# Attention phase of the raw Bass macaron kernel: PE, ScalarE and VectorE work per tile reordered so the next tile's transpose runs earlier

A Trainium2 kernel in raw Bass, reviewed for correctness before it was run.

## The reference

~~~python
import numpy as np
import jax
import jax.numpy as jnp
def _softmax(x, axis=-1):
    return jax.nn.softmax(x, axis=axis)
def _gelu(x):
    return jax.nn.gelu(x, approximate=True)
def _silu(x):
    return jax.nn.silu(x)
def _sigmoid(x):
    return jax.nn.sigmoid(x)
def _layernorm(x, axis=-1, eps=1e-05):
    m = jnp.mean(x, axis=axis, keepdims=True)
    v = jnp.var(x, axis=axis, keepdims=True)
    return (x - m) / jnp.sqrt(v + eps)
def _scatter_add(tgt, idx, src, axis=0):
    return tgt.at[idx].add(src)
def _segment_sum(src, seg, n):
    return jax.ops.segment_sum(src, seg, n)
kernel_name = 'mk_macaron_d1_jaxref_r8_f735e7'
def setup_inputs(seed: int=0):
    np.random.seed(seed)
    _w = jnp.asarray
    def _L0_attn_setup():
        import jax, jax.numpy as jnp
        import numpy as np
        D_MODEL = 128
        N_HEADS = 16
        D_HEAD = D_MODEL // N_HEADS
        EPS = 1e-06
        B, N = (1, 256)
        def _phi(x):
            return jax.nn.elu(x) + 1.0
        def _split_heads(y, b, n):
            return y.reshape(b, n, N_HEADS, D_HEAD).transpose(0, 2, 1, 3)
        key = jax.random.key(seed)
        ks = jax.random.split(key, 10)
        s = 1.0 / np.sqrt(D_MODEL)
        return {'x': jax.random.normal(ks[0], (B, N, D_MODEL), dtype=jnp.float32), 'mask': jnp.tril(jnp.ones((N, N), dtype=bool)), 'Wq': jax.random.normal(ks[1], (D_MODEL, D_MODEL), dtype=jnp.float32) * s, 'bq': jax.random.normal(ks[2], (D_MODEL,), dtype=jnp.float32) * s, 'Wk': jax.random.normal(ks[3], (D_MODEL, D_MODEL), dtype=jnp.float32) * s, 'bk': jax.random.normal(ks[4], (D_MODEL,), dtype=jnp.float32) * s, 'Wv': jax.random.normal(ks[5], (D_MODEL, D_MODEL), dtype=jnp.float32) * s, 'bv': jax.random.normal(ks[6], (D_MODEL,), dtype=jnp.float32) * s, 'Wo': jax.random.normal(ks[7], (D_MODEL, D_MODEL), dtype=jnp.float32) * s, 'bo': jax.random.normal(ks[8], (D_MODEL,), dtype=jnp.float32) * s}
    _L0_attn_in = _L0_attn_setup()
    def _L0_ffn_setup():
        import jax, jax.numpy as jnp
        import numpy as np
        NUM_EXPERTS = 8
        TOP_K = 2
        B, S, D, DF = (4, 256, 128, 512)
        key = jax.random.key(seed)
        ks = jax.random.split(key, 5)
        scale_in = 1.0 / np.sqrt(D)
        scale_ff = 1.0 / np.sqrt(DF)
        return {'x': jax.random.normal(ks[0], (B, S, D), dtype=jnp.float32), 'Wg': jax.random.normal(ks[1], (D, NUM_EXPERTS), dtype=jnp.float32) * scale_in, 'W1': jax.random.normal(ks[2], (NUM_EXPERTS, D, DF), dtype=jnp.float32) * scale_in, 'b1': jnp.zeros((NUM_EXPERTS, DF), dtype=jnp.float32), 'W2': jax.random.normal(ks[3], (NUM_EXPERTS, DF, D), dtype=jnp.float32) * scale_ff, 'b2': jnp.zeros((NUM_EXPERTS, D), dtype=jnp.float32)}
    _L0_ffn_in = _L0_ffn_setup()
    _d = {'L0_attn_x': _L0_attn_in['x'], 'L0_attn_mask': _L0_attn_in['mask'], 'L0_attn_Wq': _L0_attn_in['Wq'], 'L0_attn_bq': _L0_attn_in['bq'], 'L0_attn_Wk': _L0_attn_in['Wk'], 'L0_attn_bk': _L0_attn_in['bk'], 'L0_attn_Wv': _L0_attn_in['Wv'], 'L0_attn_bv': _L0_attn_in['bv'], 'L0_attn_Wo': _L0_attn_in['Wo'], 'L0_attn_bo': _L0_attn_in['bo'], 'L0_ffn_Wg': _L0_ffn_in['Wg'], 'L0_ffn_W1': _L0_ffn_in['W1'], 'L0_ffn_b1': _L0_ffn_in['b1'], 'L0_ffn_W2': _L0_ffn_in['W2'], 'L0_ffn_b2': _L0_ffn_in['b2']}
    _x0 = _d['L0_attn_x']
    _d['L0_attn_x'] = jax.random.normal(jax.random.fold_in(jax.random.key(seed), 1), (1, 2048, 128), dtype=_x0.dtype)
    del _x0
    return _d
def reference(L0_attn_x, L0_attn_mask, L0_attn_Wq, L0_attn_bq, L0_attn_Wk, L0_attn_bk, L0_attn_Wv, L0_attn_bv, L0_attn_Wo, L0_attn_bo, L0_ffn_Wg, L0_ffn_W1, L0_ffn_b1, L0_ffn_W2, L0_ffn_b2):
    def _L0_attn_ref(x, mask, Wq, bq, Wk, bk, Wv, bv, Wo, bo):
        import jax, jax.numpy as jnp
        import numpy as np
        D_MODEL = 128
        N_HEADS = 16
        D_HEAD = D_MODEL // N_HEADS
        EPS = 1e-06
        B, N = (1, 256)
        def _phi(x):
            return jax.nn.elu(x) + 1.0
        def _split_heads(y, b, n):
            return y.reshape(b, n, N_HEADS, D_HEAD).transpose(0, 2, 1, 3)
        b, n, _ = x.shape
        q = _phi(_split_heads(x @ Wq.T + bq, b, n))
        k = _phi(_split_heads(x @ Wk.T + bk, b, n))
        v = _split_heads(x @ Wv.T + bv, b, n)
        kv = jnp.einsum('bhnd,bhne->bhnde', k, v)
        kv_prefix = jnp.cumsum(kv, axis=2)
        k_prefix = jnp.cumsum(k, axis=2)
        numer = jnp.einsum('bhnd,bhnde->bhne', q, kv_prefix)
        denom = jnp.einsum('bhnd,bhnd->bhn', q, k_prefix)[..., None]
        out_heads = numer / (denom + EPS)
        merged = out_heads.transpose(0, 2, 1, 3).reshape(b, n, D_MODEL)
        return merged @ Wo.T + bo
    def _L0_ffn_ref(x, Wg, W1, b1, W2, b2):
        import jax, jax.numpy as jnp
        import numpy as np
        NUM_EXPERTS = 8
        TOP_K = 2
        B, S, D, DF = (4, 256, 128, 512)
        gate_logits = jnp.einsum('bsd,de->bse', x, Wg)
        top_w, top_i = jax.lax.top_k(gate_logits, TOP_K)
        top_w = jax.nn.softmax(top_w.astype(jnp.float32), axis=-1).astype(x.dtype)
        onehot = jax.nn.one_hot(top_i, NUM_EXPERTS, dtype=x.dtype)
        w_per_expert = jnp.einsum('bske,bsk->bse', onehot, top_w)
        results = jnp.zeros_like(x)
        for i in range(NUM_EXPERTS):
            h = jax.nn.gelu(jnp.einsum('bsd,df->bsf', x, W1[i]) + b1[i])
            out_i = jnp.einsum('bsf,fd->bsd', h, W2[i]) + b2[i]
            results = results + w_per_expert[..., i:i + 1] * out_i
        return results
    x = L0_attn_x
    x = x + 0.5 * _L0_ffn_ref(_layernorm(x, axis=-1), L0_ffn_Wg, L0_ffn_W1, L0_ffn_b1, L0_ffn_W2, L0_ffn_b2)
    x = x + _L0_attn_ref(_layernorm(x, axis=-1), L0_attn_mask, L0_attn_Wq, L0_attn_bq, L0_attn_Wk, L0_attn_bk, L0_attn_Wv, L0_attn_bv, L0_attn_Wo, L0_attn_bo)
    x = x + 0.5 * _L0_ffn_ref(_layernorm(x, axis=-1), L0_ffn_Wg, L0_ffn_W1, L0_ffn_b1, L0_ffn_W2, L0_ffn_b2)
    return x
_drawn_inputs = setup_inputs
def setup_inputs(seed=0):
    import zlib
    import numpy as np
    out = dict(_drawn_inputs(seed))
    spreads = {'L0_ffn_b1': (0.0, 0.1), 'L0_ffn_b2': (0.0, 0.1)}
    factors = {'L0_attn_bq': 22.089, 'L0_attn_bk': 26.072, 'L0_attn_Wq': 3.116}
    for name, (base, spread) in spreads.items():
        noise = np.random.default_rng([zlib.crc32(name.encode()), seed]).standard_normal(out[name].shape)
        drawn = base * np.exp(spread * noise) if base else spread * noise
        out[name] = jnp.asarray(drawn.astype(out[name].dtype))
    for name, factor in factors.items():
        out[name] = (out[name] * factor).astype(out[name].dtype)
    return out
~~~

## The kernel before

This version passed the check below.

Parts that the change does not touch are left out, as marked.

~~~python
from contextlib import ExitStack
import concourse.bass as bass
from concourse import mybir
F32 = mybir.dt.float32
F32R = mybir.dt.float32r
BF16 = mybir.dt.bfloat16
I32 = mybir.dt.int32
U32 = mybir.dt.uint32
ALU = mybir.AluOpType
ACT = mybir.ActivationFunctionType
AX = mybir.AxisListType
P = 128
RING = 3
def at_least(eng, sem, value):
    if isinstance(value, int) and value <= 0:
        return
    eng.wait_ge(sem, value)
def macaron_kernel(nc, x_d, Wq, bq, Wk, bk, Wv, bv, Wo, bo, Wg, W1b, W2, b2, out_d):
    T, D = x_d.shape[1], x_d.shape[2]
    E, DF = W2.shape[0], W2.shape[1]
    H, DH = 16, D // 16
    NT = T // P
    FC = DF // P
    TOPK = 2
    NS = (TOPK * T + E * (P - 1)) // P
    QD = 3 * D
    VE = DH + 1
    PAD = 2 * TOPK * T
    LN_EPS, ATT_EPS = 1e-5, 1e-6
    CH = 4
    NC = NT // CH
    HOTS = ((0, 8), (8, 16), (16, 20))
    ACT_Q, POOL_Q = 20, 30
    assert D == P and NS % RING == 0 and T & (T - 1) == 0
    with ExitStack() as ctx:
        def sb(name, shape, dt=F32):
            return ctx.enter_context(nc.sbuf_tensor(name, shape, dt))
        def sem(name):
            return ctx.enter_context(nc.semaphore(name))
        banks = ctx.enter_context(nc.psum_tensor("banks", [P, 8, 512], F32))
# ... lines 41 to 150 left out
        xn_rows = [nc.dram_tensor(f"xn_rows{f}", [T, D], F32).ap() for f in range(2)]
        y_rows = [nc.dram_tensor(f"y_rows{f}", [TOPK * T, D], F32).ap() for f in range(2)]
# ... lines 153 to 189 left out
        GATE_A = (NT // 2, NT - CH)
        def logit_bank(f, late): return banks[:, 0, 0:NT * E] if late else (banks[:, 4, QD:QD + NT * E] if f else banks[:, 6, 0:NT * E])
        before_bank = banks[:, 7, 0:NT * E]
        count_bank = banks[:, 1, 0:E]
# ... lines 194 to 269 left out
        def _(pool):
# ... lines 271 to 274 left out
            g.memset(before[:, :, :], 1.0).then_inc(const_step, 1)
            g.memset(head_mask[:, :, :], 1.0).then_inc(const_step, 1)
            pool.wait_ge(const_step, 5)
            g.affine_select(out=ident[:, :], in_=ident[:, :], compare_op=ALU.not_equal, fill=1.0, base=0,
# ... lines 279 to 310 left out
            pool.wait_ge(const_step, 14)
            g.memset(vx[:, :, :, :], 1.0).then_inc(consts, 1)
            g.memset(state[:, :], 0.0).then_inc(consts, 1)
            pool.wait_ge(b2_in, 16 * NT)
            g.tensor_tensor(b2_blk[:, :, :], b2_rep[:, :].unsqueeze(1).to_broadcast([P, NT, P]),
                            tile_mask[:, :].unsqueeze(2).to_broadcast([P, NT, P]), ALU.mult).then_inc(b2_blk_ready, 1)
            def ffn_moves(f):
                pool.wait_ge(hi_ready, f + 1)
                KT = TOPK * NT
                g.tensor_tensor(hi_val[:, :, 1, :], hi_hot[:, :, :],
                                pair_no[:, :].unsqueeze(2).to_broadcast([P, KT, NS]), ALU.mult).then_inc(pair_ready, 1)
                for q in range(POOL_Q, KT):
                    g.tensor_scalar(lo_hot[:, q, :], lane_no[:, :], lo_f[:, q:q + 1], None,
# ... lines 324 to 346 left out
            def add_first(f):
                for t in range(0, NT, 2):
# ... lines 349 to 351 left out
                    g.tensor_tensor(y_back[:, 0, t:t + 2, :], y_back[:, 0, t:t + 2, :], x[:, t:t + 2, :],
                                    ALU.add).then_inc(x_first, 1)
                    if f == 0 and t == 2 * CH:
                        reciprocal_root(0, 0, CH)
            ffn_moves(0)
            add_first(0)
            def outer(i, r):
                pool.wait_ge(phi_sb, i + 1)
                pool.wait_ge(v_sb, i + 1)
                at_least(pool, prefix_ps, i - 1)
                k4 = qk[:, r, P:2 * P].rearrange("p (h d) -> p h d", h=H).unsqueeze(1).to_broadcast([P, DH, H, DH])
                v4 = vx[:, r, 0:DH, :].unsqueeze(3).to_broadcast([P, DH, H, DH])
                o4 = kv[:, r, :, :].rearrange("p e (h d) -> p e h d", h=H)
                g.tensor_tensor(o4, k4, v4, ALU.mult).then_inc(kv_sb, 1)
            def ln3_moments(j):
                pool.wait_ge(stats_ready, j * 2 + (NT + 2))
# ... lines 368 to 370 left out
                pool.wait_ge(ln3_step, j * 7 + 2)
                g.tensor_tensor(halves[:, :, :], halves[:, :, :], scales[:, :, :], ALU.mult).then_inc(ln3_step, 1)
                g.tensor_tensor(quarter_apart[:, :], apart[:, :], quarter[:, :], ALU.mult).then_inc(ln3_step, 1)
                pool.wait_ge(ln3_step, j * 7 + 4)
                g.tensor_tensor(apart[:, :], apart[:, :], quarter_apart[:, :], ALU.mult).then_inc(ln3_step, 1)
                g.tensor_tensor(var_2[:, :], halves[:, :, 1], eps_2[:, :], ALU.add).then_inc(ln3_step, 1)
                pool.wait_ge(ln3_step, j * 7 + 6)
# ... lines 378 to 380 left out
                pool.wait_ge(ln3_root, j + 1)
                g.tensor_tensor(shift_3[:, cols], halves[:, :, 0], rstd_3[:, cols], ALU.mult).then_inc(ln3_ready, 1)
            outer(0, 0)
            reciprocal_root(1, CH, NT)
# ... lines 385 to 396 left out
        def _(act):
            s = nc.scalar
            def ffn(f):
# ... lines 400 to 422 left out
                def rows(i, r):
                    act.wait_ge(xg_ps, base + i + 1)
                    at_least(act, h_ps, base + i - RING + 1)
                    s.copy(xgT[:, r, :], xg_bank).then_inc(xg_sb, 1)
                def step(i, r, lead=True):
                    if lead:
                        rows(i + 2, (r + 2) % RING)
                    act.wait_ge(h_biased, base + i + 1)
# ... lines 431 to 439 left out
                for r in range(RING):
                    step(NS - RING + r, r, lead=(r + 2 < RING))
                if f == 0:
                    s.activation(warm[:, :], gap[:, 0:1], ACT.Exp)
                act.wait_ge(w_allT_ps, f + 1)
                s.copy(w_allT[:, :], w_allT_bank).then_inc(w_allT_sb, 1)
                for t in range(NT):
                    if t % CH == 0:
                        act.wait_ge(y_loaded[t // CH], 16 * TOPK * (f + 1))
                    s.activation(y_back[:, 0, t, :], y_back[:, 0, t, :], ACT.Copy,
                                 scale=half_w[:, 0, t:t + 1]).then_inc(y0_weighted, 1)
            ffn(0)
            def norm_3(j, r):
                t = 2 * j + r
                act.wait_ge(ln3_ready, j + 1)
                if not (isinstance(j, int) and j == 0):
                    act.wait_ge(xnT_ps, t + (NC - 1))
                    act.wait_ge(xn_stored, t * 16 + 16 * (NC - 1))
                s.activation(xn_ring[:, r, :], x[:, bass.ds(t, 1), :].rearrange("p a d -> p (a d)"), ACT.Identity,
                             bias=shift_3[:, bass.ds(t, 1)], scale=rstd_3[:, bass.ds(t, 1)]).then_inc(xn_ready, 1)
            def turned_3(j, r, bank):
                act.wait_ge(xnT_ps, 2 * j + r + (NC + 1))
                s.copy(xnT[:, r * P:(r + 1) * P], bank).then_inc(xnT_sb, 1)
            def norm(i, r):
                if isinstance(i, int) and i == CH:
                    act.wait_ge(shift_ready, 2)
                at_least(act, xa_ps, i - 1)
                s.activation(xa[:, r, :], x[:, bass.ds(i, 1), :].rearrange("p a d -> p (a d)"), ACT.Identity,
                             bias=shift[:, bass.ds(i, 1)], scale=rstd[:, bass.ds(i, 1)]).then_inc(xa_sb, 1)
            def pre(i, r, gate=None):
                act.wait_ge(xa_ps, i + 1)
                if gate is not None:
                    turned_3(gate, r, xn_bank)
                at_least(act, qkv_ps, i - 1)
                s.copy(xaT[:, r, :], xa_bank).then_inc(xaT_sb, 1)
                act.wait_ge(qkv_ps, i + 1)
                at_least(act, exp_sb, i - 1)
                s.activation(neg[:, r, :], qkv_bank[:, 0:2 * P], ACT.Relu, scale=-1.0).then_inc(neg_sb, 1)
                at_least(act, kv_sb, i - 1)
                at_least(act, state_ps, i - 1)
                s.copy(vx[:, r, 0:DH, :], qkv_bank[:, 2 * P:QD].rearrange("p (h d) -> p d h", h=H)).then_inc(v_sb, 1)
                act.wait_ge(neg_sb, i + 1)
                at_least(act, phi_sb, i - 1)
                s.activation(expo[:, r, :], neg[:, r, :], ACT.Exp, scale=-1.0).then_inc(exp_sb, 1)
            def post(i, r):
                act.wait_ge(m_ps, i + 1)
                at_least(act, proj_ps, i - 1)
                s.copy(mT[:, r, :], m_bank).then_inc(mT_sb, 1)
            act.wait_ge(consts, 14)
            act.wait_ge(shift_ready, 1)
            norm(0, 0)
            norm(1, 1)
            pre(0, 0)
            pre(1, 1)
            norm(2, 0)
            def attn(j, r, lead=True, last_norm=False):
                i = 2 * j + r
                known = isinstance(j, int)
                act.wait_ge(qT_ps, i + 1)
                at_least(act, inter_ps, i - 1)
                s.copy(qT[:, r, :], qT_bank).then_inc(qT_sb, 1)
                if not (known and i == 0):
                    post(i - 1, 1 - r)
                gate = None if known and j < 2 else j - 2
                if lead:
                    pre(i + 2, r, gate)
                else:
                    turned_3(gate, r, xn_bank)
                if not (known and i + 3 >= NT):
                    norm(i + 3, 1 - r)
                if not (known and i < 3):
                    norm_3(j - 2 + r, 1 - r)
            for j in range(2):
                for r in range(2):
                    attn(j, r)
            with act.Fori(2, NT // 2 - 2) as j:
                for r in range(2):
                    attn(j, r)
            for i in range(NT - 4, NT):
                attn(i // 2, i % 2, lead=(i < NT - 2))
            norm_3(NT // 2 - 2, 1)
            for r in range(2):
                turned_3(NT // 2 - 2, r, xn_tail_bank(r))
            post(NT - 1, (NT - 1) % 2)
            for r in range(2):
                norm_3(NT // 2 - 1, r)
            for r in range(2):
                turned_3(NT // 2 - 1, r, xn_tail_bank(2 + r))
            ffn(1)
        @block.vector
        def _(dve):
            v = nc.vector
            steps = [0]
            def link(ins):
                steps[0] += 1
                ins.then_inc(dve_step, 1)
                dve.wait_ge(dve_step, steps[0])
            def variance(a, b, done):
# ... lines 538 to 541 left out
                link(v.tensor_tensor(m_dif[:, a:b], me, mo, ALU.subtract))
                v.tensor_scalar(mean[:, a:b], m_sum[:, a:b], 0.5, None, ALU.mult).then_inc(dve_step, 1)
                steps[0] += 1
                link(v.scalar_tensor_tensor(out=v_dif[:, a:b], in0=m_dif[:, a:b], scalar=0.25, in1=m_dif[:, a:b],
                                            op0=ALU.mult, op1=ALU.mult))
                link(v.scalar_tensor_tensor(out=v_dif[:, a:b], in0=v_sum[:, a:b], scalar=1.0 / D, in1=v_dif[:, a:b],
                                            op0=ALU.mult, op1=ALU.add))
                v.tensor_scalar(var[:, a:b], v_dif[:, a:b], LN_EPS, None, ALU.add).then_inc(done, 1)
            def attention_shift(k, a, b):
                dve.wait_ge(att_rstd, k + 1)
                v.scalar_tensor_tensor(out=shift[:, a:b], in0=mean[:, a:b], scalar=-1.0, in1=rstd[:, a:b],
                                       op0=ALU.mult, op1=ALU.mult).then_inc(shift_ready, 1)
            def gate_and_route(f):
                if f == 0:
                    dve.wait_ge(consts, 14)
                for late, (a, b) in enumerate(((0, GATE_A[f]), (GATE_A[f], NT))):
# ... lines 558 to 569 left out
                    link(v.tensor_reduce(rank[:, a:b, :], beats[:, a:b, :, :], AX.X, ALU.add))
                v.tensor_scalar(chosen[:, :, :], rank[:, :, :], float(TOPK), None, ALU.is_lt).then_inc(chosen_ready, 1)
                v.tensor_scalar(is_rank[:, 0, :, :], rank[:, :, :], 0.0, None, ALU.is_equal).then_inc(dve_step, 1)
                steps[0] += 1
                link(v.tensor_scalar(is_rank[:, 1, :, :], rank[:, :, :], 1.0, None, ALU.is_equal))
                dve.wait_ge(counts_ps, f + 1)
                link(v.tensor_copy(tiles_of[:, :], count_bank))
# ... lines 577 to 579 left out
                link(v.tensor_tensor(below[:, :, :], before[:, :, :],
                                     tiles_of[:, :].unsqueeze(1).to_broadcast([P, E, E]), ALU.mult))
                link(v.tensor_reduce(first_tile[:, :], below[:, :, :], AX.X, ALU.add))
                v.tensor_tensor(end_tile[:, :], first_tile[:, :], tiles_of[:, :], ALU.add).then_inc(dve_step, 1)
                steps[0] += 1
                link(v.tensor_scalar(first_tile[:, :], first_tile[:, :], float(P), None, ALU.mult))
                link(v.tensor_tensor(slot[:, :, :], before_bank.rearrange("p (t e) -> p t e", e=E),
                                     first_tile[:, :].unsqueeze(1).to_broadcast([P, NT, E]), ALU.add))
                link(v.tensor_tensor(picked[:, :, :, :], is_rank[:, :, :, :],
                                     slot[:, :, :].unsqueeze(1).to_broadcast([P, TOPK, NT, E]), ALU.mult))
                with nc.allow_low_precision(reason="whole numbers below 2 ** 24, summed in float32"):
                    link(v.tensor_reduce(pos_i[:, :], picked[:, :, :, :].rearrange("p k t e -> p (k t) e"),
                                         AX.X, ALU.add))
                v.tensor_scalar(hi_i[:, :], pos_i[:, :], 7, None, ALU.logical_shift_right).then_inc(dve_step, 1)
                steps[0] += 1
                link(v.tensor_scalar(lo_i[:, :], pos_i[:, :], P - 1, None, ALU.bitwise_and))
                v.tensor_copy(hi_f[:, :], hi_i[:, :]).then_inc(dve_step, 1)
                steps[0] += 1
# ... lines 598 to 600 left out
                KT = TOPK * NT
                v.tensor_tensor(hi_hot[:, :, :], slot_no[:, :].unsqueeze(1).to_broadcast([P, KT, NS]),
                                hi_f[:, :].unsqueeze(2).to_broadcast([P, KT, NS]), ALU.is_equal).then_inc(hi_ready, 1)
                dve.wait_ge(hi_ready, f + 1)
                v.tensor_scalar(hi_val[:, :, 0, :], hi_hot[:, :, :], own_lane[:, 0:1], None,
                                ALU.mult).then_inc(hot_ready, 1)
                for a, b in HOTS:
                    v.tensor_tensor(lo_hot[:, a:b, :], lane_no[:, :].unsqueeze(1).to_broadcast([P, b - a, P]),
                                    lo_f[:, a:b].unsqueeze(2).to_broadcast([P, b - a, P]),
                                    ALU.is_equal).then_inc(hot_ready, 1)
                both = logit[:, :, :].unsqueeze(1).to_broadcast([P, TOPK, NT, E])
                link(v.tensor_tensor(picked[:, :, :, :], is_rank[:, :, :, :], both, ALU.mult))
                link(v.tensor_reduce(top[:, :, :], picked[:, :, :, :], AX.X, ALU.add))
                v.tensor_tensor(gap[:, :], top[:, 1, :], top[:, 0, :], ALU.subtract).then_inc(gap_ready, 1)
                link(v.tensor_tensor(past[:, :, :], slot_no[:, :].unsqueeze(2).to_broadcast([P, NS, E]),
                                     end_tile[:, :].unsqueeze(1).to_broadcast([P, NS, E]), ALU.is_ge))
                link(v.tensor_reduce(expert_f[:, :], past[:, :, :], AX.X, ALU.add))
                v.tensor_scalar(expert_w[:, :], expert_f[:, :], float(E - 1), float(DF), ALU.min, ALU.mult).then_inc(dve_step, 1)
                steps[0] += 1
                v.tensor_scalar(expert_i[:, :], expert_f[:, :], float(E - 1), None, ALU.min).then_inc(experts_ready, 1)
                dve.wait_ge(back_ps, f + 1)
                link(v.tensor_copy(back[:, :], back_bank))
                v.tensor_scalar(empty[:, :], back[:, NS:2 * NS], 0.0, float(PAD), ALU.is_equal, ALU.mult).then_inc(dve_step, 1)
                steps[0] += 1
                link(v.scalar_tensor_tensor(out=row_f[:, :], in0=back[:, NS:2 * NS], scalar=float(P), in1=back[:, 0:NS],
                                            op0=ALU.mult, op1=ALU.add))
                link(v.scalar_tensor_tensor(out=dst_row[:, :], in0=row_f[:, :], scalar=-float(P), in1=empty[:, :],
                                            op0=ALU.add, op1=ALU.add))
                v.tensor_scalar(src_row[:, :], dst_row[:, :], T - 1, None, ALU.bitwise_and).then_inc(table_ready, 1)
                dve.wait_ge(gap_exp_ready, f + 1)
                link(v.tensor_scalar(gap_den[:, :], gap_exp[:, :], 1.0, 2.0, ALU.add, ALU.mult))
                link(v.reciprocal(half_w[:, 0, :], gap_den[:, :]))
                link(v.tensor_tensor(half_w[:, 1, :], half_w[:, 0, :], gap_exp[:, :], ALU.mult))
                link(v.tensor_tensor(w_pair[:, :, :, :], is_rank[:, :, :, :],
                                     half_w[:, :, :].unsqueeze(3).to_broadcast([P, TOPK, NT, E]), ALU.mult))
                v.tensor_tensor(w_all[:, :, :], w_pair[:, 0, :, :], w_pair[:, 1, :, :], ALU.add).then_inc(w_all_ready, 1)
            def experts(f):
# ... lines 638 to 650 left out
                LAG = 2
# ... lines 652 to 655 left out
                with dve.Fori(1, NS // RING) as j:
                    for r in range(RING):
                        hidden(j * RING + r, r)
                        output(j if r >= LAG else j - 1, (r - LAG) % RING)
                output(NS // RING - 1, RING - 2)
                output(NS // RING - 1, RING - 1)
            def combine(f):
# ... lines 663 to 666 left out
                for t in range(NT):
                    dve.wait_ge(x_first, (NT * f + t) // 2 + 1)
                    v.scalar_tensor_tensor(out=x[:, t, :], in0=y_back[:, 1, t, :],
                                           scalar=half_w[:, 1, t:t + 1], in1=y_back[:, 0, t, :],
                                           op0=ALU.mult, op1=ALU.add).then_inc(x_final if f else x_mid, 1)
                    if f == 0 and t:
                        dve.wait_ge(x_mid, t)
                        v.bn_stats(stats[:, t - 1, :], x[:, t - 1, :]).then_inc(stats_ready, 1)
                        if t == CH:
                            dve.wait_ge(stats_ready, CH)
                            variance(0, CH, att_var)
                    if f == 0 and t == 2 * CH + 2:
                        attention_shift(0, 0, CH)
                if f == 0:
# ... lines 681 to 684 left out
            def start_half(half):
# ... lines 686 to 695 left out
                for t in range(a, b):
                    v.tensor_scalar(xn[:, t, :], x[:, t, :], mean[:, t:t + 1], rstd[:, t:t + 1],
                                    ALU.subtract, ALU.mult).then_inc(xn_ready, 1)
            start_half(0)
            start_half(1)
            gate_and_route(0)
            dve.wait_ge(attn_in, 16 * 12)
            v.tensor_scalar(row_0[:, :], own_lane[0:2, :], 0.0, None, ALU.is_equal).then_inc(dve_step, 1)
            steps[0] += 1
            link(v.tensor_copy(bias_hi[:, :], bias[:, :]))
            link(v.tensor_tensor(bias_lo[:, :], bias[:, :], bias_hi[:, :].bitcast(F32), ALU.subtract))
            link(v.tensor_scalar(bias_lo[:, :], bias_lo[:, :], own_lane[0:2, 0:1], None, ALU.mult))
            v.scalar_tensor_tensor(out=bias_2[:, :], in0=bias_hi[:, :].bitcast(F32), scalar=row_0[:, 0:1],
                                   in1=bias_lo[:, :], op0=ALU.mult, op1=ALU.add).then_inc(bias_split, 1)
            experts(0)
            combine(0)
            def phi(i, r):
                dve.wait_ge(exp_sb, i + 1)
                at_least(dve, local_sb, i - 1)
                at_least(dve, kv_sb, i - 1)
                at_least(dve, state_ps, i - 1)
                v.scalar_tensor_tensor(out=qk[:, r, :], in0=qkv_bank[:, 0:2 * P], scalar=0.0, in1=expo[:, r, :],
                                       op0=ALU.max, op1=ALU.add).then_inc(phi_sb, 1)
            def attend(i, r):
                first = isinstance(i, int) and i == 0
                dve.wait_ge(prefix_ps, i + 1)
                at_least(dve, local_sb, i)
                q4 = qk[:, r, 0:P].unsqueeze(1).unsqueeze(1).to_broadcast([P, 3, VE // 3, P])
                v.tensor_tensor(prod[:, :].rearrange("p (b e n) -> p b e n", b=3, n=P),
                                prefix_bank.rearrange("p b (e n) -> p b e n", n=P), q4, ALU.mult).then_inc(prod_sb, 1)
                dve.wait_ge(prod_sb, i + 1)
                at_least(dve, nd_sb, i)
                v.tensor_reduce(local[:, :, :].rearrange("p e h -> p (e h)"),
                                prod[:, :].rearrange("p (g d) -> p g d", d=DH), AX.X, ALU.add).then_inc(local_sb, 1)
                dve.wait_ge(state_ps, i + 1)
                v.tensor_tensor(state[:, :], state_bank, head_mask[:, :, :].rearrange("p e h -> p (e h)"),
                                ALU.mult).then_inc(state_sb, 1)
                dve.wait_ge(local_sb, i + 1)
                dve.wait_ge(inter_ps, i + 1)
                v.tensor_tensor(nd[:, :, :].rearrange("p e h -> p (e h)"), inter_bank,
                                local[:, :, :].rearrange("p e h -> p (e h)"), ALU.add).then_inc(nd_sb, 1)
                if not first:
                    residual(i - 1)
                dve.wait_ge(nd_sb, i + 1)
                v.tensor_scalar(den[:, :], nd[:, DH, :], ATT_EPS, None, ALU.add).then_inc(den_sb, 1)
                dve.wait_ge(den_sb, i + 1)
                v.reciprocal(rden[:, :], den[:, :]).then_inc(rden_sb, 1)
                if not first:
                    moments(i - 1)
                dve.wait_ge(rden_sb, i + 1)
                at_least(dve, m_ps, i - 1)
                v.tensor_tensor(merged[:, r, :].rearrange("p (h d) -> p d h", h=H), nd[:, 0:DH, :],
                                rden[:, :].unsqueeze(1).to_broadcast([P, DH, H]), ALU.mult).then_inc(merged_sb, 1)
            def residual(i):
                dve.wait_ge(proj_ps, i + 1)
                xt = x[:, bass.ds(i, 1), :].rearrange("p a d -> p (a d)")
                v.tensor_tensor(xt, proj_bank, xt, ALU.add).then_inc(x_attn, 1)
            def moments(i):
                dve.wait_ge(x_attn, i + 1)
                v.bn_stats(stats[:, bass.ds(i, 1), :].rearrange("p a d -> p (a d)"),
                           x[:, bass.ds(i, 1), :].rearrange("p a d -> p (a d)")).then_inc(stats_ready, 1)
            phi(0, 0)
            def attn(i, r, phis=True):
                if phis:
                    phi(i + 1, 1 - r)
                if isinstance(i, int) and i == 0:
                    attention_shift(1, CH, NT)
                attend(i, r)
            for i in range(2):
                attn(i, i)
            with dve.Fori(1, NT // 2 - 1) as j:
                for r in range(2):
                    attn(2 * j + r, r)
            attn(NT - 2, 0)
            attn(NT - 1, 1, phis=False)
            residual(NT - 1)
# ... lines 772 to 776 left out
        def _(pe):
            mm = nc.tensor.matmul
            pe.wait_ge(consts, 14)
            def gate():
                def turn(c):
                    for t in range(c * CH, (c + 1) * CH):
# ... lines 783 to 785 left out
                def logits(c):
                    pe.wait_ge(xnT_sb, c + 1)
                    bank = logit_bank(0, c * CH >= GATE_A[0])
                    for t in range(c * CH, (c + 1) * CH):
                        last = mm(bank[:, t * E:(t + 1) * E], xnT[:, t * P:(t + 1) * P], wg[:, :], start=True, stop=True)
                    if (c + 1) * CH in (GATE_A[0], NT):
                        last.then_inc(logits_ps, 1)
# ... lines 793 to 803 left out
            def route(f):
                pe.wait_ge(chosen_ready, f + 1)
                for t in range(NT):
                    mm(count_bank, ones_bf[:, :], chosen[:, t, :], start=(t == 0), stop=(t == NT - 1))
                for t in range(NT - 1):
                    left = NT - 1 - t
                    mm(before_bank[:, (t + 1) * E:], ones_bf[:, :],
                       chosen[:, t, :].unsqueeze(1).to_broadcast([P, left, E]), start=(t == 0),
                       stop=False, skip_group_check=True)
                last = mm(before_bank, strict_bf[:, :], chosen[:, :, :].rearrange("p t e -> p (t e)"),
                          start=False, stop=True, skip_group_check=True)
                last.then_inc(counts_ps, 1)
                KT = TOPK * NT
                pe.wait_ge(pair_ready, (KT - POOL_Q + 1) * f + 1)
                for q in range(KT):
# ... lines 819 to 823 left out
                    if q >= POOL_Q:
                        pe.wait_ge(pair_ready, (KT - POOL_Q + 1) * f + 1 + q - POOL_Q + 1)
                    last = mm(back_bank, lo_hot[:, q, :], hi_val[:, q, :, :].rearrange("p a s -> p (a s)"),
                              start=(q == 0), stop=(q == KT - 1))
                last.then_inc(back_ps, 1)
            def experts(f):
# ... lines 830 to 833 left out
                def hidden(j, r, ahead):
# ... lines 835 to 840 left out
                    for c in range(FC):
                        last = mm(h_bank(q)[:, c * P:(c + 1) * P], w1b[:, q, c * P:(c + 1) * P], xgT[:, q, :],
                                  start=True, stop=True)
                    last.then_inc(h_ps, 1)
                def output(i, r):
# ... lines 846 to 848 left out
                    for c in range(FC):
                        last = mm(y_bank(r), h_act[:, r, c * P:(c + 1) * P], w2[:, bass.ds(col + c * P, P)],
                                  start=(c == 0), stop=(c == FC - 1))
                    last.then_inc(y_ps, 1)
# ... lines 853 to 858 left out
                def step(j, r, last=False):
                    i = j * RING + r
                    if not (last and r + 2 >= RING):
                        transposed_rows(j, r, 2)
                    if not (last and r + 1 >= RING):
                        hidden(j, r, 1)
                    if not (isinstance(i, int) and i == 0):
                        output(i - 1, (r - 1) % RING)
                transposed_rows(0, 0, 0)
# ... lines 868 to 871 left out
                with pe.Fori(1, NS // RING - 1) as j:
                    for r in range(RING):
                        step(j, r)
                for r in range(RING):
                    step(NS // RING - 1, r, last=True)
                output(NS - 1, (NS - 1) % RING)
                if f == 0:
                    pe.wait_ge(b2_blk_ready, 1)
                pe.wait_ge(w_all_ready, f + 1)
                pe.transpose(w_allT_bank, w_all[:, :, :].rearrange("p t e -> p (t e)"), ident[:, :]).then_inc(w_allT_ps, 1)
                pe.wait_ge(w_allT_sb, f + 1)
                pe.wait_ge(y_sb, NS * (f + 1))
                for c in range(NC):
                    last = mm(banks[:, 2 + c, :], w_allT[:, :],
                              b2_blk[:, c * CH:(c + 1) * CH, :].rearrange("p t n -> p (t n)"), start=True, stop=True)
                    last.then_inc(b2_ps, 1)
            gate()
            route(0)
            experts(0)
            wqkv = w_attn[:, 0:3, :].rearrange("p k n -> p (k n)")
            def turn_3(j, r, bank):
                pe.wait_ge(xn_ready, 2 * j + r + (NT + 1))
                pe.transpose(bank, xn_ring[:, r, :], ident[:, :]).then_inc(xnT_ps, 1)
            def gate_3(j, r, late=False, done=False):
                t = 2 * j + r
                pe.wait_ge(xnT_sb, t + (NC + 1))
                last = mm(logit_bank(1, late)[:, bass.ds(t * E, E)], xnT[:, r * P:(r + 1) * P], wg[:, :],
                          start=True, stop=True)
                if done:
                    last.then_inc(logits_ps, 1)
            def turn_x(i, r, gate=None):
                pe.wait_ge(xa_sb, i + 1)
                at_least(pe, xaT_sb, i)
                at_least(pe, qT_sb, i - 1)
                if gate is not None:
                    turn_3(gate, r, xn_bank)
                pe.transpose(xa_bank, xa[:, r, :], ident[:, :]).then_inc(xa_ps, 1)
            def project(i, r, gate=None):
                at_least(pe, phi_sb, i)
                at_least(pe, exp_sb, i)
                if gate is not None:
                    gate_3(gate, r)
                mm(qkv_bank, ones2[:, :], bias_2[:, 0:QD], start=True, stop=False)
                pe.wait_ge(xaT_sb, i + 1)
                mm(qkv_bank, xaT[:, r, :], wqkv, start=False, stop=True).then_inc(qkv_ps, 1)
            def turn_m(i, r):
                pe.wait_ge(merged_sb, i + 1)
                at_least(pe, x_attn, i)
                pe.transpose(m_bank, merged[:, r, :], ident[:, :]).then_inc(m_ps, 1)
            def out_proj(i, r):
                pe.wait_ge(mT_sb, i + 1)
                mm(proj_bank, ones2[:, :], bias_2[:, QD:], start=True, stop=False)
                mm(proj_bank, mT[:, r, :], w_attn[:, 3, :], start=False, stop=True).then_inc(proj_ps, 1)
            def attn(j, r, lead=True):
                i = 2 * j + r
                first = isinstance(i, int) and i == 0
                gate = None if isinstance(j, int) and j < 2 else j - 2
                pe.wait_ge(phi_sb, i + 1)
                pe.wait_ge(xaT_sb, i + 2 if lead else NT)
                pe.transpose(qT_bank, qk[:, r, 0:P], ident[:, :]).then_inc(qT_ps, 1)
                pe.wait_ge(kv_sb, i + 1)
                at_least(pe, prod_sb, i)
                n = VE // 3
                for b in range(2):
                    mm(prefix_bank[:, b, :], tri[:, :], kv[:, r, b * n:(b + 1) * n, :].rearrange("p e n -> p (e n)"),
                       start=True, stop=True)
                mm(prefix_bank[:, 2, 0:2 * P], tri[:, :], kv[:, r, 2 * n:, :].rearrange("p e n -> p (e n)"),
                   start=True, stop=True)
                mm(prefix_bank[:, 2, 2 * P:], tri[:, :], qk[:, r, P:2 * P], start=True, stop=True).then_inc(prefix_ps, 1)
                if not first:
                    turn_m(i - 1, 1 - r)
                if lead:
                    turn_x(i + 2, r, gate)
                pe.wait_ge(qT_sb, i + 1)
                if not first:
                    pe.wait_ge(state_sb, i)
                at_least(pe, nd_sb, i)
                mm(inter_bank, qT[:, r, :], state[:, :], start=True, stop=True).then_inc(inter_ps, 1)
                mm(state_bank, qk[:, r, P:2 * P], vx[:, r, :, :].rearrange("p e h -> p (e h)"),
                   start=first, stop=True, skip_group_check=True).then_inc(state_ps, 1)
                if not first:
                    out_proj(i - 1, 1 - r)
                if lead:
                    project(i + 2, r, gate)
                else:
                    turn_3(gate, r, xn_bank)
                    pe.wait_ge(phi_sb, NT)
                    pe.wait_ge(exp_sb, NT)
                    gate_3(gate, r, done=(i == GATE_A[1] + 3))
            pe.wait_ge(bias_split, 1)
            for i in range(2):
                turn_x(i, i)
                project(i, i)
            for j in range(2):
                for r in range(2):
                    attn(j, r)
            with pe.Fori(2, NT // 2 - 1) as j:
                for r in range(2):
                    attn(j, r)
            for r in range(2):
                attn(NT // 2 - 1, r, lead=False)
            pe.wait_ge(prod_sb, NT)
            turn_3(NT // 2 - 2, 0, xn_tail_bank(0))
            turn_3(NT // 2 - 2, 1, xn_tail_bank(1))
            turn_m(NT - 1, (NT - 1) % 2)
            out_proj(NT - 1, (NT - 1) % 2)
            for r in range(2):
                gate_3(NT // 2 - 2, r, late=True)
            for r in range(2):
                turn_3(NT // 2 - 1, r, xn_tail_bank(2 + r))
            for r in range(2):
                gate_3(NT // 2 - 1, r, late=True, done=(r == 1))
            route(1)
            experts(1)
_INS = ['L0_attn_x', 'L0_attn_Wq', 'L0_attn_bq', 'L0_attn_Wk', 'L0_attn_bk', 'L0_attn_Wv', 'L0_attn_bv',
        'L0_attn_Wo', 'L0_attn_bo', 'L0_ffn_Wg', 'W1b', 'L0_ffn_W2', 'L0_ffn_b2']
def kernel(**inputs):
# ... lines 989 to 994 left out
    E, D, DF = W1.shape
    inputs['W1b'] = _np.concatenate([W1, b1.reshape(E, DF // P, P).transpose(0, 2, 1)], axis=2)
    arrays, args = {}, []
    for name in _INS:
        a = _np.ascontiguousarray(inputs[name])
        arrays[f"in_{name}"] = a
        args.append(nc.dram_tensor(f"in_{name}", a.shape, _mybir.dt.from_np(a.dtype), kind="ExternalInput").ap())
    shape = inputs['L0_attn_x'].shape
    out = nc.dram_tensor("out_0", shape, _mybir.dt.float32, kind="ExternalOutput").ap()
# ... lines 1004 to 1007 left out
~~~

## The change

The change shortens the critical path of each attention tile. PE transposes tile i+2's normalized rows directly after tile i's query transpose, and ScalarE evacuates both PSUM results back to back before the output path and the exponentials. The state update moves later on PE and VectorE, so the numerator, the residual and the next projection no longer queue behind it. `pre` is split into `copy_x` and `exponentials` to allow this order.

~~~diff
--- before.py
+++ after.py
@@ -466,13 +466,17 @@
                 at_least(act, xa_ps, i - 1)
                 s.activation(xa[:, r, :], x[:, bass.ds(i, 1), :].rearrange("p a d -> p (a d)"), ACT.Identity,
                              bias=shift[:, bass.ds(i, 1)], scale=rstd[:, bass.ds(i, 1)]).then_inc(xa_sb, 1)
             def pre(i, r, gate=None):
+                copy_x(i, r, gate)
+                exponentials(i, r)
+            def copy_x(i, r, gate=None):
                 act.wait_ge(xa_ps, i + 1)
                 if gate is not None:
                     turned_3(gate, r, xn_bank)
                 at_least(act, qkv_ps, i - 1)
                 s.copy(xaT[:, r, :], xa_bank).then_inc(xaT_sb, 1)
+            def exponentials(i, r):
                 act.wait_ge(qkv_ps, i + 1)
                 at_least(act, exp_sb, i - 1)
                 s.activation(neg[:, r, :], qkv_bank[:, 0:2 * P], ACT.Relu, scale=-1.0).then_inc(neg_sb, 1)
                 at_least(act, kv_sb, i - 1)
@@ -494,16 +498,20 @@
             norm(2, 0)
             def attn(j, r, lead=True, last_norm=False):
                 i = 2 * j + r
                 known = isinstance(j, int)
+                gate = None if known and j < 2 else j - 2
                 act.wait_ge(qT_ps, i + 1)
+                if lead:
+                    act.wait_ge(xa_ps, i + 3)
                 at_least(act, inter_ps, i - 1)
                 s.copy(qT[:, r, :], qT_bank).then_inc(qT_sb, 1)
+                if lead:
+                    copy_x(i + 2, r, gate)
                 if not (known and i == 0):
                     post(i - 1, 1 - r)
-                gate = None if known and j < 2 else j - 2
                 if lead:
-                    pre(i + 2, r, gate)
+                    exponentials(i + 2, r)
                 else:
                     turned_3(gate, r, xn_bank)
                 if not (known and i + 3 >= NT):
                     norm(i + 3, 1 - r)
@@ -726,19 +734,19 @@
                 dve.wait_ge(prod_sb, i + 1)
                 at_least(dve, nd_sb, i)
                 v.tensor_reduce(local[:, :, :].rearrange("p e h -> p (e h)"),
                                 prod[:, :].rearrange("p (g d) -> p g d", d=DH), AX.X, ALU.add).then_inc(local_sb, 1)
-                dve.wait_ge(state_ps, i + 1)
-                v.tensor_tensor(state[:, :], state_bank, head_mask[:, :, :].rearrange("p e h -> p (e h)"),
-                                ALU.mult).then_inc(state_sb, 1)
                 dve.wait_ge(local_sb, i + 1)
                 dve.wait_ge(inter_ps, i + 1)
                 v.tensor_tensor(nd[:, :, :].rearrange("p e h -> p (e h)"), inter_bank,
                                 local[:, :, :].rearrange("p e h -> p (e h)"), ALU.add).then_inc(nd_sb, 1)
                 if not first:
                     residual(i - 1)
                 dve.wait_ge(nd_sb, i + 1)
                 v.tensor_scalar(den[:, :], nd[:, DH, :], ATT_EPS, None, ALU.add).then_inc(den_sb, 1)
+                dve.wait_ge(state_ps, i + 1)
+                v.tensor_tensor(state[:, :], state_bank, head_mask[:, :, :].rearrange("p e h -> p (e h)"),
+                                ALU.mult).then_inc(state_sb, 1)
                 dve.wait_ge(den_sb, i + 1)
                 v.reciprocal(rden[:, :], den[:, :]).then_inc(rden_sb, 1)
                 if not first:
                     moments(i - 1)
@@ -898,14 +906,12 @@
                 last = mm(logit_bank(1, late)[:, bass.ds(t * E, E)], xnT[:, r * P:(r + 1) * P], wg[:, :],
                           start=True, stop=True)
                 if done:
                     last.then_inc(logits_ps, 1)
-            def turn_x(i, r, gate=None):
+            def turn_x(i, r):
                 pe.wait_ge(xa_sb, i + 1)
                 at_least(pe, xaT_sb, i)
                 at_least(pe, qT_sb, i - 1)
-                if gate is not None:
-                    turn_3(gate, r, xn_bank)
                 pe.transpose(xa_bank, xa[:, r, :], ident[:, :]).then_inc(xa_ps, 1)
             def project(i, r, gate=None):
                 at_least(pe, phi_sb, i)
                 at_least(pe, exp_sb, i)
@@ -928,8 +934,12 @@
                 gate = None if isinstance(j, int) and j < 2 else j - 2
                 pe.wait_ge(phi_sb, i + 1)
                 pe.wait_ge(xaT_sb, i + 2 if lead else NT)
                 pe.transpose(qT_bank, qk[:, r, 0:P], ident[:, :]).then_inc(qT_ps, 1)
+                if lead:
+                    if gate is not None:
+                        turn_3(gate, r, xn_bank)
+                    turn_x(i + 2, r)
                 pe.wait_ge(kv_sb, i + 1)
                 at_least(pe, prod_sb, i)
                 n = VE // 3
                 for b in range(2):
@@ -939,22 +949,20 @@
                    start=True, stop=True)
                 mm(prefix_bank[:, 2, 2 * P:], tri[:, :], qk[:, r, P:2 * P], start=True, stop=True).then_inc(prefix_ps, 1)
                 if not first:
                     turn_m(i - 1, 1 - r)
-                if lead:
-                    turn_x(i + 2, r, gate)
                 pe.wait_ge(qT_sb, i + 1)
                 if not first:
                     pe.wait_ge(state_sb, i)
                 at_least(pe, nd_sb, i)
                 mm(inter_bank, qT[:, r, :], state[:, :], start=True, stop=True).then_inc(inter_ps, 1)
-                mm(state_bank, qk[:, r, P:2 * P], vx[:, r, :, :].rearrange("p e h -> p (e h)"),
-                   start=first, stop=True, skip_group_check=True).then_inc(state_ps, 1)
                 if not first:
                     out_proj(i - 1, 1 - r)
                 if lead:
                     project(i + 2, r, gate)
-                else:
+                mm(state_bank, qk[:, r, P:2 * P], vx[:, r, :, :].rearrange("p e h -> p (e h)"),
+                   start=first, stop=True, skip_group_check=True).then_inc(state_ps, 1)
+                if not lead:
                     turn_3(gate, r, xn_bank)
                     pe.wait_ge(phi_sb, NT)
                     pe.wait_ge(exp_sb, NT)
                     gate_3(gate, r, done=(i == GATE_A[1] + 3))
~~~

## The check

The check is the build for the chip, then a run in the instruction-level simulator with its race detector on. The run must end, and the outputs must be finite and agree with the reference within bounds. The ways it can end:

A. it passes
B. a data race: two accesses to the same memory (SBUF, PSUM or DRAM) that nothing orders, a PSUM bank conflict among them
C. a semaphore race: a wait that different increments can meet, or an increment or clear that is not ordered with a wait and can change what the wait sees
D. deadlock or hang: instructions wait on each other for ever, whether the build finds the cycle, the simulator stops, or the run times out
E. NaN or inf turns up in an output or on the way
F. wrong values: finite, but they differ from the reference by more than the check allows
G. a read of memory that was never written or still holds another tile's data, or an access out of bounds
H. the build refuses the kernel: no space, an operand or instruction that the hardware rules do not allow, or a check of the builder such as low-precision accumulation
I. the chip stops the program with an error

## The review, before the run

**PE against ScalarE over `qT_bank` and `xa_bank` (highest risk).** The patch moves `turn_x(i + 2, r)` to just behind the query transpose. It also adds a wait on ScalarE ahead of the query copy. Both sides need real numbers.

PE in `attn(0, 0)`:
- It waits `phi_sb >= 1` and `xaT_sb >= 2`, then transposes into `qT_bank`, so `qT_ps` becomes 1.
- It enters `turn_x(2, 0)`. `pe.wait_ge(xa_sb, 3)` is met by `norm(2, 0)`, which ScalarE runs before its loop. `at_least(pe, xaT_sb, 2)` is met by `pre(0, 0)` and `pre(1, 1)`.
- `at_least(pe, qT_sb, i - 1)` with i = 2 is a real wait for `qT_sb >= 1`, because `at_least` skips only values of zero or below.
- Only after that wait does the transpose raise `xa_ps` from 2 to 3.

ScalarE in `attn(0, 0)`:
- `act.wait_ge(qT_ps, 1)` is met.
- `act.wait_ge(xa_ps, i + 3)` asks for 3. The prologue's `turn_x(0)` and `turn_x(1)` give 2, and the third increment is the one PE is holding back.
- The only increment of `qT_sb` shown, `s.copy(qT[:, r, :], qT_bank).then_inc(qT_sb, 1)`, stands after this wait.

PE therefore waits for `qT_sb` 1 before producing `xa_ps` 3, and ScalarE waits for `xa_ps` 3 before producing `qT_sb` 1. Both queues are in order, so neither wait can be passed. Every lead tile has the same cycle: `turn_x(i + 2)` wants `qT_sb >= i + 1`, and ScalarE wants `xa_ps >= i + 3` first.

In the old order `turn_x` came after the prefix matmuls, and ScalarE copied `qT` on `qT_ps` and an earlier tile's `inter_ps`, so the wait was satisfiable. The wait presumably keeps PE's write to `xa_bank` away from ScalarE's read of `qT_bank`. The new ScalarE wait does the same job from the other side. The old one should have dropped to the previous tile's copy, that is `i - 2`.

**Can another engine break the cycle?**
- VectorE can finish `phi(1)`, but `attend(0)` stops at `prefix_ps >= 1`. The prefix matmuls now stand behind `turn_x` on PE.
- Pool can run `outer(1, 1)` and then also depends on later `phi` results.
- No code shown outside these two places raises `qT_sb` or `xa_ps`. The waits in `norm` and `copy_x` agree with counts that start at zero.

**The path up to that point is live.** `project(1)` waits for `phi_sb >= 1` and `exp_sb >= 1`, which `pre(0, 0)` and `phi(0, 0)` provide. `pre(1, 1)` then completes, so `xaT_sb` reaches 2. The program gets as far as the cycle.

**Other moves, checked and found safe:**
- State matmul after `project(i + 2)`: it reads `qk` and `vx` of slot r. `phi(i + 2)` and the `vx` copy of tile i+2 both wait for `state_ps >= i + 1`, so neither operand is overwritten early.
- `project(i + 2)` into `qkv_bank`: `phi_sb >= i + 2` and `exp_sb >= i + 2` cover the earlier readers.
- VectorE state update after `den`: it still waits for `state_ps >= i + 1`, and PE's next inter matmul waits for `state_sb`. `residual(i - 1)` needs `proj_ps >= i`, which `out_proj` raises before the state matmul.
- `turn_3` before `turn_x`: `xaT_sb >= i + 2` at the head of `attn` covers the previous `turned_3` copy from `xn_bank`, which precedes that `xaT` copy on ScalarE. Its `xn_ready` value is supplied by `norm_3` in the preceding tile.
- `copy_x` before `post`: its `qkv_ps >= i + 1` comes from `project(i)`, issued before the preceding trip, so it closes no loop.
- Shapes, dtypes and arithmetic are unchanged.

The place that deserves the least trust is `at_least(pe, qT_sb, i - 1)` in `turn_x`, read against `act.wait_ge(xa_ps, i + 3)`. The run stops at the first attention tile, before any output is written, so later races or wrong values cannot show first.

A 2%, B 2%, C 1%, D 93%, E 0.5%, F 0.5%, G 0.5%, H 0.3%, I 0.2%

Forecast: D

## The result

The version deadlocked.

~~~text
DeadlockException: Deadlock detected!
simulate(): machine quiescent with 30 timeline(s) still parked — deadlock:
  core 0 I-1490: parked on SemWait { wait: SyncWait { sync_type: semaphore, id: 172, ant_name: Some("xa_ps"), wait_mode: sem_ge_imm, wait_value: Some(3), wait_reg: None }, receive_overhead_ns: 8 }
  core 0 I-1492: parked on DeviceAcquire { device: Engine { engine: Activation, component: WAIT_STAGE }, role: OTHER, parts: DeviceParts { mask: 65535, mode: 0 } }
  core 0 I-2284: parked on SemWait { wait: SyncWait { sync_type: semaphore, id: 182, ant_name: Some("prefix_ps"), wait_mode: sem_ge_imm, wait_value: Some(1), wait_reg: None }, receive_overhead_ns: 7 }
  core 0 I-2286: parked on DeviceAcquire { device: Engine { engine: DVE, component: WAIT_STAGE }, role: OTHER, parts: DeviceParts { mask: 65535, mode: 0 } }
  core 0 I-2288: parked on DeviceAcquire { device: Engine { engine: DVE, component: WAIT_STAGE }, role: OTHER, parts: DeviceParts { mask: 65535, mode: 0 } }
  core 0 I-3319: parked on DeviceAcquire { device: Engine { engine: PE, component: WAIT_STAGE }, role: OTHER, parts: DeviceParts { mask: 65535, mode: 0 } }
  core 0 I-3319: parked on SemWait { wait: SyncWait { sync_type: semaphore, id: 180, ant_name: Some("qT_sb"), wait_mode: sem_ge_imm, wait_value: Some(1), wait_reg: None }, receive_overhead_ns: 29 }
  core 0 I-3321: parked on DeviceAcquire { device: Engine { engine: PE, component: WAIT_STAGE }, role: OTHER, parts: DeviceParts { mask: 65535, mode: 0 } }
  core 0 I-3322: parked on DeviceAcquire { device: Engine { engine: PE, component: WAIT_STAGE }, role: OTHER, parts: DeviceParts { mask: 65535, mode: 0 } }
  core 0 I-3323: parked on DeviceAcquire { device: Engine { engine: PE, component: WAIT_STAGE }, role: OTHER, parts: DeviceParts { mask: 65535, mode: 0 } }
  core 0 I-3324: parked on DeviceAcquire { device: Engine { engine: PE, component: WAIT_STAGE }, role: OTHER, parts: DeviceParts { mask: 65535, mode: 0 } }
  core 0 I-3326: parked on DeviceAcquire { device: Engine { engine: PE, component: WAIT_STAGE }, role: OTHER, parts: DeviceParts { mask: 65535, mode: 0 } }
  core 0 I-3328: parked on DeviceAcquire { device: Engine { engine: PE, component: WAIT_STAGE }, role: OTHER, parts: DeviceParts { mask: 65535, mode: 0 } }
  core 0 I-4204: parked on SemWait { wait: SyncWait { sync_type: semaphore, id: 127, ant_name: Some("xn_ready"), wait_mode: sem_ge_reg, wait_value: None, wait_reg: Some("SP_tmp_280") }, receive_overhead_ns: 0 }
[cut]
~~~

## The repair

A later version passed the same check. Against the failing version:

~~~diff
--- before.py
+++ after.py
@@ -904,19 +904,18 @@
                 t = 2 * j + r
                 pe.wait_ge(xnT_sb, t + (NC + 1))
                 last = mm(logit_bank(1, late)[:, bass.ds(t * E, E)], xnT[:, r * P:(r + 1) * P], wg[:, :],
                           start=True, stop=True)
                 if done:
                     last.then_inc(logits_ps, 1)
             def turn_x(i, r):
                 pe.wait_ge(xa_sb, i + 1)
                 at_least(pe, xaT_sb, i)
-                at_least(pe, qT_sb, i - 1)
                 pe.transpose(xa_bank, xa[:, r, :], ident[:, :]).then_inc(xa_ps, 1)
             def project(i, r, gate=None):
                 at_least(pe, phi_sb, i)
                 at_least(pe, exp_sb, i)
                 if gate is not None:
                     gate_3(gate, r)
                 mm(qkv_bank, ones2[:, :], bias_2[:, 0:QD], start=True, stop=False)
                 pe.wait_ge(xaT_sb, i + 1)
                 mm(qkv_bank, xaT[:, r, :], wqkv, start=False, stop=True).then_inc(qkv_ps, 1)
@@ -928,18 +927,19 @@
                 pe.wait_ge(mT_sb, i + 1)
                 mm(proj_bank, ones2[:, :], bias_2[:, QD:], start=True, stop=False)
                 mm(proj_bank, mT[:, r, :], w_attn[:, 3, :], start=False, stop=True).then_inc(proj_ps, 1)
             def attn(j, r, lead=True):
                 i = 2 * j + r
                 first = isinstance(i, int) and i == 0
                 gate = None if isinstance(j, int) and j < 2 else j - 2
                 pe.wait_ge(phi_sb, i + 1)
                 pe.wait_ge(xaT_sb, i + 2 if lead else NT)
+                at_least(pe, qT_sb, i)
                 pe.transpose(qT_bank, qk[:, r, 0:P], ident[:, :]).then_inc(qT_ps, 1)
                 if lead:
                     if gate is not None:
                         turn_3(gate, r, xn_bank)
                     turn_x(i + 2, r)
                 pe.wait_ge(kv_sb, i + 1)
                 at_least(pe, prod_sb, i)
                 n = VE // 3
                 for b in range(2):
~~~

## Which parts matter

Each of these was run through the same check:

- only the part of the repair at lines 913 to 913 (from `at_least(pe, qT_sb, i - 1)`) of the failing version: passed the check
- only the part of the repair at lines 937 to 937 (from `pe.transpose(qT_bank, qk[:, r, 0:P], ident[:, :]).then_inc(qT_ps, 1)`) of the failing version: deadlocked, as before

## Why

**The two waits that face each other.** By the code both are needed for the fault, and the move of the call is not. `turn_x` on PE holds the old line `at_least(pe, qT_sb, i - 1)`. The patch adds `act.wait_ge(xa_ps, i + 3)` on ScalarE, ahead of the copy that raises `qT_sb`. The patch also moves the call `turn_x(i + 2, r)` to just behind the query transpose.

**PE in code order, `attn(0, 0)`:**
1. The transpose into `qT_bank` raises `qT_ps` to 1.
2. `turn_x(2, 0)` reaches `at_least(pe, qT_sb, i - 1)`. With i = 2 this is a real wait for `qT_sb >= 1`.
3. Behind it stands the transpose into `xa_bank`, which would raise `xa_ps` from 2 to 3. The first 2 came from `turn_x(0)` and `turn_x(1)`, where the same line asks for -1 and 0 and is skipped.
4. The prefix matmuls come after that.

**ScalarE in code order, `attn(0, 0)`:**
1. `act.wait_ge(qT_ps, i + 1)` is met.
2. `act.wait_ge(xa_ps, i + 3)` asks for 3.
3. Behind it stands `s.copy(qT[:, r, :], qT_bank).then_inc(qT_sb, 1)`.

PE is held at its step 2 by ScalarE's step 3. ScalarE is held at its step 2 by PE's step 3. Each increment stands behind the wait that needs the other.

**The message.** It shows `xa_ps` with wait value 3, followed by an entry for the Activation wait stage. It shows `qT_sb` with wait value 1 on an instruction that also waits for PE's stage. It shows `prefix_ps` with wait value 1, which is VectorE in `attend(0, 0)`.

PE has a second wait for `qT_sb` 1, `pe.wait_ge(qT_sb, i + 1)` before the inter matmul. It stands after the prefix matmuls. Since `prefix_ps` never reached 1, PE stopped at the earlier one, inside `turn_x`. On ScalarE the new wait is the first in the queue to ask `xa_ps` for 3, because `pre(1, 1)` asked only for 2. The `xn_ready` wait with `SP_tmp_280` is most simply a follower: tile results that would feed it are never reached.

**Why the old order worked.** `turn_x` waited for the query copy, but ScalarE's copy of `qT` waited for `qT_ps` and an earlier tile's `inter_ps`, not for the `xa_ps` count that this `turn_x` raises. The edge ran one way.

**The repair.** Deleting `at_least(pe, qT_sb, i - 1)` removes PE's half of the cycle. That deletion alone passed the check. It is a cure, not a silencing: the race detector was on, and the opposite order, PE's transpose before ScalarE's copy, is still enforced by `act.wait_ge(xa_ps, i + 3)`.

The added `at_least(pe, qT_sb, i)` alone deadlocked as before, so it plays no part in removing the fault. By the code it is also redundant: the previous tile's `pe.wait_ge(qT_sb, i + 1)` already made PE wait for that same count. The moves of the state matmul and the state update stayed unchanged and are unrelated.

**Not settled.** Whether `qT_bank` shares a PSUM bank with `xa_bank` or with `xn_bank`, which `turn_3` now writes just before `turn_x`, and so whether the ScalarE wait is needed at all. Dropping that wait and keeping PE's line would also break the cycle on paper (not run).

## On a chip

The chip would most likely hang, because the two waits and the increments behind them sit in the program itself and no checker setting creates them. This rests on the code and on the Trainium skill's page "Debugging Trainium Hangs", which names unsatisfiable semaphore waits as a cause of hangs; no run on a chip is shown.

## The review in hindsight

The review was right, and for the cause that the runs confirm. The deciding step was "PE therefore waits for `qT_sb` 1 before producing `xa_ps` 3, and ScalarE waits for `xa_ps` 3 before producing `qT_sb` 1." It reached that by counting real values: 2 from the two prologue transposes, and a threshold of 1 that `at_least` does not skip. It also checked that execution gets that far, and it predicted that VectorE would stop at `prefix_ps` 1, which the message shows.

One remark asks for more than is needed: "The old one should have dropped to the previous tile's copy, that is `i - 2`." The run with the line simply deleted passed. The previous tile's `pe.wait_ge(qT_sb, i + 1)`, which precedes it in PE's order, already supplies that count.

## What to carry to other kernels

When a producer is moved earlier and a new wait reverses the order of two engines' work, look for the old wait that enforced the opposite order, including one hidden in a helper whose body barely changes. Write both engines' sequences for one trip with real semaphore values, and check that no increment stands behind a wait that, through the other engine, depends on that same increment. Before replacing a wait that closes a cycle, check whether an earlier wait in the same engine's order already gives the needed count; here deleting it passed the check, with the new ScalarE wait still holding the order.
